# A change to a kernel

A Trainium2 kernel in raw Bass. Each change is traced through the code before it is run; then its result is given, and at the end why.

## The inputs

The reference program's inputs, by name, type and shape:

~~~text
x: float32 [4, 512, 256]
ctx_1024: float32 [4, 512, 256]
mask_BxS2_ff1: float32 [4, 512]
L0_xattn_wq: float32 [256, 256]
L0_xattn_wk: float32 [256, 256]
L0_xattn_wv: float32 [256, 256]
L0_xattn_ln_gamma: float32 [256]
L0_xattn_ln_beta: float32 [256]
L0_xattn_dense_w: float32 [256, 256]
L0_xattn_dense_b: float32 [256]
L0_ffn_gate_w: float32 [8, 256]
L0_ffn_w1: float32 [8, 1024, 256]
L0_ffn_w2: float32 [8, 256, 1024]
~~~

## The kernel

This version passes the check below. Parts that the changes do not touch are left out, as marked.

~~~python
from contextlib import ExitStack
import concourse.bass as bass
import numpy as np
from concourse import mybir
F32 = mybir.dt.float32
F16 = mybir.dt.float16
I32 = mybir.dt.int32
U32 = mybir.dt.uint32
ALU = mybir.AluOpType
ACT = mybir.ActivationFunctionType
AX = mybir.AxisListType
P = 128
B, S, D = 4, 512, 256
N = B * S
DC = D // P
H, DH = 16, 16
HPC = P // DH
E, F, TOPK = 8, 1024, 2
FC = F // P
NT = N // P
NH = S // H
NLT = P // NH
TPB = S // P
ST = N * TOPK // P + E - 1
UNIT = D * F // P
VA = P + 2
KVW = P + HPC
NORM1, NORM2 = 2.0 ** 11, 2.0 ** 15
GATE_UP = 2.0 ** 12
PAD = N
EPS_IN, EPS_LN, EPS_K = 1e-5, 1e-6, 1e-6
CONSTS = {}
# ... lines 33 to 38 left out
CW = _at
# ... lines 40 to 42 left out
    def put(name, value):
        a, b = CONSTS[name]
        c[:, a:b] = value
# ... lines 46 to 60 left out
def build(nc, xq, xr, ctxT, maskT, wq, wkv, wd, gamma, beta, gbT, bd, gw, w1, w2, consts, out):
    x2_rows = nc.dram_tensor("x2_rows", [N + P, 2 * D], F16).ap()
    with ExitStack() as stack:
        def sb(name, shape, dt=F32):
            return stack.enter_context(nc.sbuf_tensor(name, shape, dt))
        def sem(name):
            return stack.enter_context(nc.semaphore(name))
        bank = [stack.enter_context(nc.psum_tensor(f"bank{i}", [P, 512], F32)) for i in range(8)]
# ... lines 69 to 85 left out
        def const(name):
            a, b = CONSTS[name]
            return c_sb[:, a:b]
        ident = const("ident")
        x_sb = sb("x_sb", [P, NT, D])
        mask_sb = sb("mask_sb", [P, NT])
        masks_sb = sb("masks_sb", [P, NT, 2])
        ctx_sb = x_sb[:, 0:TPB, :].rearrange("p t (c n) -> p t c n", c=DC)
        kv_stat = sb("kv_stat", [P, 2, 2, 6])
        kv_mv = sb("kv_mv", [P, 2, 2, 2])
        kv_std = sb("kv_std", [P, 2, 2])
        kv_sc = sb("kv_sc", [P, 2, 2, 2])
        kv_rs, kv_nmr = kv_sc[:, :, 0], kv_sc[:, :, 1]
        v_sc = sb("v_sc", [P, 2, 2])
        work1 = sb("work1", [P, 6 * D + 2 * DC * VA + 224])
        k_n, k_g, kp_sb = (work1[:, i * 2 * D:(i + 1) * 2 * D].rearrange("p (a d) -> p a d", a=2) for i in range(3))
        va_sb = work1[:, 6 * D:6 * D + 2 * DC * VA].rearrange("p (a c n) -> p a c n", a=2, c=DC)
        kvg_sb = sb("kvg_sb", [P, DC, P])
        kvacc_sb = sb("kvacc_sb", [P, DC, VA])
        kvbd = sb("kvbd", [P, B, DC, KVW])
        x_stat = sb("x_stat", [P, 2, 6])
        x_mv1 = sb("x_mv1", [P, TPB, 2])
        x_mv = sb("x_mv", [P, NT, 2])
        x_std = sb("x_std", [P, NT])
        x_rs = sb("x_rs", [P, NT])
        def place(k):
            return w_sb[:, k + 1:k + 3].rearrange("p a (t d) -> p (a t) d", d=D)
        xq_sb = place(E + 2)
        att_sb = place(E + 4)
        heads_sb = place(E + 6)
        work = sb("work", [P, 9, 2, D])
        xn_sb, xT_sb, qn_sb, qr_sb, qpT_sb, head_sb, aT_sb, on_sb, x2T_sb = (work[:, i] for i in range(9))
        squares = work[:, 0:4].rearrange("p i a d -> p (i a d)")
        x1_sb, x2_sb = wkv_sb[:, 0].rearrange("p (a d) -> p a d", a=2), wkv_sb[:, 1].rearrange("p (a d) -> p a d", a=2)
        x2p_sb = vgb_sb[:, :, :, :].rearrange("p a c n -> p a (c n)").bitcast(F16)
        z_sb = sb("z_sb", [P, 2, H])
        stat = {k: sb(f"stat_{k}", [P, 2, 6]) for k in "qor"}
        mv = {k: sb(f"mv_{k}", [P, 2, 2]) for k in "qor"}
        std = {k: sb(f"std_{k}", [P, 2, 1]) for k in "qor"}
        rs = {k: sb(f"rs_{k}", [P, 2, 1]) for k in "qor"}
        nmr = {k: sb(f"nmr_{k}", [P, 2, 1]) for k in "qor"}
        lg_sb = sb("lg_sb", [P, 2, E])
        top_v = sb("top_v", [P, 2, 8])
        top_i = sb("top_i", [P, 2, 8], U32)
        carved = [0]
        def carve(*shape):
            size = int(np.prod(shape))
            a = carved[0]
            carved[0] += size
            names = "abc"[:len(shape)]
            spread = " ".join(names)
            return work1[:, a:a + size].rearrange(f"p ({spread}) -> p {spread}", **dict(zip(names, shape)))
        onehot = carve(TOPK * NT, E).rearrange("p (k t) e -> p k t e", k=TOPK)
        choice_v, choice_i = carve(TOPK, NT), carve(TOPK, NT)
        picked = carve(TOPK * NT, E)
        chosen = carve(NT, E)
        totT, incl, tiles_cmp, base = (carve(E, NT) for _ in range(4))
        pos = carve(NT, E)
        exp_cmp = carve(ST, E)
        gdiff = carve(3, NT)
        gate = carve(TOPK, NT)
        tiles_of = carve(E)
        ends = carve(E)
        starts = carve(E)
        dest = carve(TOPK * NT)
        dest_i = carve(TOPK * NT).bitcast(I32)
        tile_i = carve(TOPK * NT).bitcast(I32)
        row_i = carve(TOPK * NT).bitcast(I32)
        tile_f = carve(TOPK * NT)
        row_f = carve(TOPK * NT)
        gate_c = carve(TOPK * NT)
        load = carve(TOPK * NT * 3 // 2).bitcast(F16).rearrange("p (k a) -> p k a", a=3)
        used = work[:, :, :, :].rearrange("p i a d -> p (i a d)").bitcast(F16)
        pairs = TOPK * NT * ST
        in_tile = used[:, 0:pairs].rearrange("p (k s) -> p k s", s=ST)
        carry = used[:, pairs:4 * pairs].rearrange("p (k a s) -> p k a s", a=3, s=ST)
        in_row = x_sb[:, 0:TOPK * NT * P // (2 * D), :].rearrange("p t d -> p (t d)").bitcast(F16).rearrange(
            "p (k r) -> p k r", r=P)
        exp_f = carve(ST)
        exp_i = carve(ST).bitcast(I32)
        slot_f = carve(ST)
        slot_row = carve(ST).bitcast(U32)
        slot_gate = carve(ST)
        slot_scale = carve(ST)
        def lent(a, n, dt=F16):
            return x_sb[:, a:a + 2 * n].rearrange("p (u n) d -> p u (n d)", u=2).bitcast(dt)
        hT_sb, xg_sb, gT_sb, y_sb = lent(0, 2), lent(8, 1), lent(10, 1), lent(12, 1, F32)
        hidden_sb = x_sb[:, 4:8, :].rearrange("p a b -> p (a b)")
        row_sb = sb("row_sb", [P, 2, 1], U32)
        grow_sb = sb("grow_sb", [P, 2, 1], U32)
        zero_sb = sb("zero_sb", [P, D])
        kv_ps, kvacc_ps = bank[0:4], bank[4:6]
        xT_ps, q_ps, qT_ps, att_ps = bank[6], (bank[7], bank[2]), bank[0], bank[1]
        aT_ps, o_ps, x2T_ps, lg_ps = bank[4], (bank[5], bank[1]), bank[2], bank[3]
        within_ps, total_ps, slots_ps = bank[6], bank[7], bank[0]
        h_ps, hT_ps, gT_ps, y_ps = bank[0:2], bank[2:4], bank[4][:, :].bitcast(F16), bank[5:7]
        total_sq = {(0, E): bank[3], (E, 2 * E - 2): bank[6], (2 * E - 2, 2 * E): bank[3]}
        consts_in, wkv_in, ctx_in, x_in = sem("consts_in"), sem("wkv_in"), [sem(f"ctx_in{i}") for i in range(4)], sem("x_in")
        small_in, late_in = sem("small_in"), sem("late_in")
        w1_in, w2_in = [sem(f"w1_in{i}") for i in range(2)], [sem(f"w2_in{i}") for i in range(E)]
        sq_done, sqsum_done, root_done, pow_done, clamp_done, inv_done, scale_done = (
            sem(n) for n in ("sq_done", "sqsum_done", "root_done", "pow_done", "clamp_done", "inv_done", "scale_done"))
        scaled_done = sem("scaled_done")
        whi_done, wlo_done, ident16_done = sem("whi_done"), sem("wlo_done"), sem("ident16_done")
        kv_done, kvstat_1, kvstat_2, kvmv_1, kvmv_2, kvstd_done, kvrs_done, kvnmr_done = (
            sem(n) for n in ("kv_done", "kvstat_1", "kvstat_2", "kvmv_1", "kvmv_2", "kvstd_done", "kvrs_done", "kvnmr_done"))
        kn_done, vn_done, kvgamma_done, kvbeta_done = (sem(n) for n in ("kn_done", "vn_done", "kvgamma_done", "kvbeta_done"))
        kp_done, va_done, vmask_done, acc_done, mask2_done = (sem(n) for n in ("kp_done", "va_done", "vmask_done", "acc_done", "mask2_done"))
        acc_copied = sem("acc_copied")
        kvbd_done, kvsum_done, kvg_done, vsc_done, vgb_done = (
            sem(n) for n in ("kvbd_done", "kvsum_done", "kvg_done", "vsc_done", "vgb_done"))
        xb_done = sem("xb_done")
        xq_in, xstat_done, xmv_done, xmvcopy_done, xstd_done, xrs_done = (
            sem(n) for n in ("xq_in", "xstat_done", "xmv_done", "xmvcopy_done", "xstd_done", "xrs_done"))
        spread_in = [sem(f"spread_in{i}") for i in range(B)]
        xn_done, xTps_done, xT_done, q_done, qn_done, relu_q = (
            sem(n) for n in ("xn_done", "xTps_done", "xT_done", "q_done", "qn_done", "relu_q"))
        qTps_done, qpT_done, attps_done, den_done, z_done, att_done = (
            sem(n) for n in ("qTps_done", "qpT_done", "attps_done", "den_done", "z_done", "att_done"))
        head_done = sem("head_done")
        aTps_done, aT_done, o_done, on_done, ogamma_done, og_done = (
            sem(n) for n in ("aTps_done", "aT_done", "o_done", "on_done", "ogamma_done", "og_done"))
        x1_done, x2_done, x2Tps_done, x2T_done, lgps_done = (
            sem(n) for n in ("x1_done", "x2_done", "x2Tps_done", "x2T_done", "lgps_done"))
        x2hi_done, x2lo_done = sem("x2hi_done"), sem("x2lo_done")
        x1_stored, x2_stored = ([sem(f"{n}{i}") for i in range(2)] for n in ("x1_stored", "x2_stored"))
        lg_done, topv_done, topi_done, choicev_done, choicei_done = (
            sem(n) for n in ("lg_done", "topv_done", "topi_done", "choicev_done", "choicei_done"))
        stat_done = {k: sem(f"stat_done_{k}") for k in "qor"}
        mv_done = {k: sem(f"mv_done_{k}") for k in "qor"}
        std_done = {k: sem(f"std_done_{k}") for k in "qor"}
        rs_done = {k: sem(f"rs_done_{k}") for k in "qor"}
        nmr_done = {k: sem(f"nmr_done_{k}") for k in "qor"}
        slot_step, chosen_done, within_done, total_done, gdiff_done, gexp_done = (
            sem(n) for n in ("slot_step", "chosen_done", "within_done", "total_done", "gdiff_done", "gexp_done"))
        spread_done, slots_done, exp_done, slot_done, gate_done = (
            sem(n) for n in ("spread_done", "slots_done", "exp_done", "slot_done", "gate_done"))
        zero_done, zero_stored = sem("zero_done"), sem("zero_stored")
        gathered = [sem(f"gathered{i}") for i in range(2)]
        grow_done, row_done, gTps_done, gT_done, hps_done = (
            sem(n) for n in ("grow_done", "row_done", "gTps_done", "gT_done", "hps_done"))
        relu_done, hTps_done = sem("relu_done"), sem("hTps_done")
        hhi_done, hlo_done, yps_done, y_done, added, grow_first = (
            sem(n) for n in ("hhi_done", "hlo_done", "yps_done", "y_done", "added", "grow_first"))
        LAG2, LAG3 = 6, 8
        SMALL, LATE = 3, 5
        def wait(eng, s, count):
            if not isinstance(count, int) or count > 0:
                eng.wait_ge(s, count)
        def plain(eng, *needs):
            eng.wait_ge(consts_in, 16)
            for s, count in needs:
                wait(eng, s, count)
        def live(t, n):
            return not isinstance(t, int) or 0 <= t < n
        def col(t):
            return bass.DynSlice(t, 1)
        def behind(t, u, k):
            return t - k, (u - k) % TPB
        def batch_of(t, u):
            return t // TPB if isinstance(t, int) else (t - u) // TPB
        def unit(k):
            return w_sb[:, col(k + 1)].rearrange("p a n -> p (a n)")
        def split(k):
            both = w_sb[:, col(k)].rearrange("p a n -> p (a n)").bitcast(F16)
            return both[:, 0:UNIT], both[:, UNIT:2 * UNIT]
        HALF = UNIT // 2
        CONV2, CONV3 = 3, 9
        SQ3 = CONV3 - 2
        SPLIT = 2 * (2 * E - 2)
        def pass1(eng, step):
            for t in range(TPB):
                step(t, t)
            with eng.Fori(1, B) as b:
                for u in range(TPB):
                    step(b * TPB + u, u)
            for t in range(NT, NT + 4):
                step(t, t % TPB)
        def pass23(eng, step, lag):
            first = lag + 2
            for t in range(first):
                step(t, t % 2)
            with eng.Fori(first // 2, NT // 2) as i:
                for u in range(2):
                    step(i * 2 + u, u)
            for t in range(NT, NT + lag):
                step(t, t % 2)
        def pass4(eng, step):
            for j in range(2):
                step(j, j)
            with eng.Fori(1, (ST - 3) // 2) as i:
                for u in range(2):
                    step(i * 2 + u, u)
            for j in range((ST - 3) // 2 * 2, ST):
                step(j, j % 2)
        block = stack.enter_context(nc.Block())
        @block.sync
        def _(sp):
# ... lines 284 to 292 left out
            with sp.Fori(1, B) as b:
                for u in range(TPB):
                    t = b * TPB + u
                    sp.wait_ge(kv_done, t - (TPB - 1))
                    sp.dma_start(ctx_sb[:, u], ctxT[:, col(t)].rearrange("p a c n -> p (a c) n")).then_inc(ctx_in[u], 16)
                sp.wait_ge(xq_in, b * 16)
                here = bass.DynSlice(b * TPB, TPB)
                sp.dma_start(xq_sb[:, here], xq[:, here]).then_inc(xq_in, 16)
            for dst, src in ((wq_sb[:, :, :], wq), (gbT_sb[:, :, :], gbT), (wd_sb[:, :, :], wd), (gw_sb[:, :, :], gw),
# ... lines 302 to 308 left out
            def spread(b):
                sp.wait_ge(att_done, (b + 1) * TPB)
                for i in range(NLT):
                    sp.dma_start(heads_sb[b * NH:(b + 1) * NH, i::NLT, :],
                                 att_sb[i * NH:(i + 1) * NH, b * TPB:(b + 1) * TPB]).then_inc(spread_in[b], 16)
# ... lines 314 to 325 left out
            def step(t, u):
                s, us = t - 4, u
                if live(s, NT):
                    wait(sp, x1_done, s + 1)
                    sp.dma_start(out[bass.DynSlice(s * P, P), :], x1_sb[:, us]).then_inc(x1_stored[us], 16)
                s, us = t - 7, (u - 7) % 2
                if live(s, NT):
                    wait(sp, x2lo_done, s + 1)
                    sp.dma_start(x2_rows[bass.DynSlice(s * P, P), :], x2p_sb[:, us]).then_inc(x2_stored[us], 16)
                if isinstance(t, int) and t == NT + 1:
                    sp.wait_ge(head_done, NT)
                    for e in (6, 7):
# ... lines 338 to 340 left out
        def _(pe):
            def transpose(dst, src, chunks, done, eye=ident):
                for c in range(chunks):
                    last = nc.tensor.transpose(dst[:, c * P:(c + 1) * P], src[:, c * P:(c + 1) * P], eye)
                last.then_inc(done, 1)
            def add_squares(a, b):
                pe.wait_ge(sq_done, b + 1)
                nc.tensor.matmul(total_sq[a, b][:, 0:b - a], const("ones"), w_sq[:, a:b],
                                 start=True, stop=True).then_inc(sqsum_done, 1)
# ... lines 350 to 372 left out
            def step2(t, u):
# ... lines 374 to 379 left out
                if live(s, NT):
                    if isinstance(s, int) and s == 1:
                        pe.wait_ge(vn_done, NT)
                    wait(pe, xT_done, s + 1)
                    wait(pe, qn_done, s - 1)
                    for c in range(DC):
                        last = nc.tensor.matmul(q_ps[us][:, 0:D], xT_sb[:, us, c * P:(c + 1) * P], wq_sb[:, c, :],
                                                start=(c == 0), stop=(c == DC - 1))
                    last.then_inc(q_done, 1)
                s, us = t - 5, (u - 5) % 2
                if live(s, NT):
                    b = s // TPB
                    wait(pe, kvbd_done, (b + 1) * DC)
                    wait(pe, kvsum_done, (b + 1) * DC)
                    wait(pe, qpT_done, s + 1)
                    wait(pe, att_done, s)
                    batch = kvbd[:, col(b)].rearrange("p a c n -> p (a c) n")
                    for c in range(DC):
                        last = nc.tensor.matmul(att_ps[:, c * KVW:(c + 1) * KVW], qpT_sb[:, us, c * P:(c + 1) * P],
                                                batch[:, c, :], start=True, stop=True)
                    last.then_inc(attps_done, 1)
                if live(t, NT):
                    wait(pe, xn_done, t + 1)
                    wait(pe, xT_done, t)
                    transpose(xT_ps, xn_sb[:, u], DC, xTps_done)
                if isinstance(t, int) and t == CONV2 - 1:
                    add_squares(0, E)
            pass23(pe, step2, LAG2)
            pe.wait_ge(kvbd_done, DC * B)
            def step3(t, u):
                s, us = t - 6, u
                if live(s, NT):
                    wait(pe, x2_done, s + 1)
                    wait(pe, x2T_done, s)
                    transpose(x2T_ps, x2_sb[:, us], DC, x2Tps_done)
                if live(t, NT):
                    wait(pe, head_done, t + 1)
                    wait(pe, aT_done, t)
                    transpose(aT_ps, head_sb[:, u], DC, aTps_done)
                s, us = t - 7, (u - 7) % 2
                if live(s, NT):
                    wait(pe, x2T_done, s + 1)
                    wait(pe, lg_done, s)
                    for c in range(DC):
                        last = nc.tensor.matmul(lg_ps[:, 0:E], x2T_sb[:, us, c * P:(c + 1) * P], gw_sb[:, c, :],
                                                start=(c == 0), stop=(c == DC - 1))
                    last.then_inc(lgps_done, 1)
                s, us = t - 1, (u - 1) % 2
                if live(s, NT):
                    wait(pe, aT_done, s + 1)
                    wait(pe, on_done, s - 1)
                    for c in range(DC):
                        nc.tensor.matmul(o_ps[us][:, 0:D], aT_sb[:, us, c * P:(c + 1) * P], wd_sb[:, c, :],
                                         start=(c == 0), stop=False)
                    nc.tensor.matmul(o_ps[us][:, 0:D], const("ones")[0:1, :], bd_sb[0:1, :],
                                     start=False, stop=True).then_inc(o_done, 1)
                if isinstance(t, int) and t == CONV3 - 1:
                    add_squares(E, 2 * E - 2)
            pass23(pe, step3, LAG3)
            pe.wait_ge(chosen_done, 1)
            flat = chosen[:, :, :].rearrange("p t e -> p (t e)")
            nc.tensor.matmul(within_ps[:, 0:NT * E], const("tri"), flat, start=True, stop=True).then_inc(within_done, 1)
            nc.tensor.matmul(total_ps[:, 0:NT * E], const("ones"), flat, start=True, stop=True).then_inc(total_done, 1)
            add_squares(2 * E - 2, 2 * E)
            for k in range(TOPK * NT):
                if k % NT == 0:
                    pe.wait_ge(spread_done, k // NT + 1)
                last = nc.tensor.matmul(slots_ps[:, 0:3 * ST], in_row[:, k, :], carry[:, k].rearrange("p a s -> p (a s)"),
                                        start=(k == 0), stop=(k == TOPK * NT - 1))
            last.then_inc(slots_done, 1)
            pe.wait_ge(exp_done, 1)
            pe.wait_ge(slot_done, 1)
            pe.wait_ge(ident16_done, 1)
            pe.wait_ge(wlo_done, 2 * E)
            def rows_T(j, par):
                wait(pe, gathered[par], (j - par) * 8 + 16)
                wait(pe, gT_done, j)
                transpose(gT_ps, xg_sb[:, par], 2 * DC, gTps_done, ident16[:, :])
            def expert(j, layer):
                e = pe.value_load(exp_i[0:1, col(j)], min_val=0, max_val=E - 1)
                return split(layer * E + e)
            def products(dst, parts, first, last):
                (s_hi, s_lo), (m_hi, m_lo) = parts
                nc.tensor.matmul(dst, s_hi, m_hi, start=first, stop=False)
                nc.tensor.matmul(dst, s_hi, m_lo, start=False, stop=False)
                return nc.tensor.matmul(dst, s_lo, m_hi, start=False, stop=last)
            def layer1(j, par):
                w = expert(j, 0)
                wait(pe, gT_done, j + 1)
                for half in range(2):
                    wait(pe, relu_done, (j - 1) * 2 + half + 1)
                    for c in range(DC):
                        last = products(h_ps[half][:, :],
                                        ([gT_sb[:, par, (i * DC + c) * P:(i * DC + c + 1) * P] for i in range(2)],
                                         [part[:, c * F + half * 512:c * F + (half + 1) * 512] for part in w]),
                                        c == 0, c == DC - 1)
                    last.then_inc(hps_done, 1)
# ... lines 477 to 501 left out
        def _(act):
            def norm(dst, src, r, m, done):
                nc.scalar.activation(dst, src, ACT.Identity, bias=m, scale=r).then_inc(done, 1)
            def root(k, s, us, eps):
                wait(act, mv_done[k], s + 1)
                nc.scalar.activation(std[k][:, us], mv[k][:, us, 1:2], ACT.Sqrt, bias=const(eps)).then_inc(std_done[k], 1)
            def sum_squares(k, before, need, count, dst=squares):
                plain(act, (need, count), (sq_done, before))
                nc.scalar.activation(dst, unit(k), ACT.Square, accum_out=w_sq[:, col(k)]).then_inc(sq_done, 1)
            def roots(a, b, parts):
                act.wait_ge(sqsum_done, parts)
                nc.scalar.activation(w_root[:, a:b], total_sq[a, b][:, 0:b - a], ACT.Sqrt).then_inc(root_done, 1)
            def leading(k, half, count, scaled=False):
                a, b = half * HALF, (half + 1) * HALF
                if scaled:
                    plain(act, (scaled_done, (count + 1) // 2))
                    nc.scalar.copy(split(k)[0][:, a:b], unit(k)[:, a:b]).then_inc(whi_done, 1)
                else:
                    plain(act, (wlo_done, count - half))
                    nc.scalar.activation(split(k)[0][:, a:b], unit(k)[:, a:b], ACT.Copy,
                                         scale=w_scale[:, col(k)]).then_inc(whi_done, 1)
            act.wait_ge(consts_in, 16)
            def step1(t, u):
# ... lines 525 to 541 left out
                s, us = t - 3, (u - 3) % TPB
                if live(s, NT) and us == TPB - 1:
                    wait(act, acc_done, s + 1)
                    wait(act, kvbd_done, batch_of(s, us) * DC)
                    for c in range(DC):
                        nc.scalar.copy(kvacc_sb[:, c], kvacc_ps[c][:, 0:VA]).then_inc(acc_copied, 1)
                e, odd = (t - u) // 2 + u // 2, u // 2
                if u % 2 == 0 and live(e - 2, E - 1):
                    sum_squares(e - 2, (t - u - 2) // 2 + odd, w1_in[odd], (e - odd) * 16)
                if live(t, NT):
                    a, b = u % 2 * HALF, (u % 2 + 1) * HALF
                    act.dma_start(unit(e)[:, a:b], w1[:, col(e)].rearrange("p a n -> p (a n)")[:, a:b]).then_inc(w1_in[odd], 16)
            pass1(act, step1)
            act.wait_ge(late_in, 16 * LATE)
            act.wait_ge(xmvcopy_done, B)
            nc.scalar.activation(x_std[:, :], x_mv[:, :, 1], ACT.Sqrt, bias=const("eps_in")).then_inc(xstd_done, 1)
            def step2(t, u):
# ... lines 559 to 574 left out
                if live(s, NT):
                    root("q", s, us, "eps_ln")
                if isinstance(t, int) and t == CONV2 - 1:
                    sum_squares(E - 1, E, w1_in[1], 16 * E, w_sb[:, 0])
                    roots(0, E, 1)
                if isinstance(t, int) and t == CONV2:
                    act.wait_ge(scale_done, 1)
                i, half = t - CONV2, (u - CONV2) % 2
# ... lines 583 to 588 left out
            def step3(t, u):
                s, us = t - 1, (u - 1) % 2
                if live(s, NT):
                    wait(act, aTps_done, s + 1)
                    nc.scalar.copy(aT_sb[:, us], aT_ps[:, 0:D]).then_inc(aT_done, 1)
                s, us = t - 3, (u - 3) % 2
                if live(s, NT):
                    wait(act, nmr_done["o"], s + 1)
                    norm(on_sb[:, us], o_ps[us][:, 0:D], rs["o"][:, us], nmr["o"][:, us], on_done)
                s, us = t - 6, u
                if live(s, NT):
                    wait(act, x2_done, s + 1)
                    wait(act, x2_stored[us], (s - us) * 8)
                    nc.scalar.copy(x2p_sb[:, us, 0:D], x2_sb[:, us]).then_inc(x2hi_done, 1)
                    wait(act, x2Tps_done, s + 1)
                    wait(act, lgps_done, s - 1)
                    nc.scalar.copy(x2T_sb[:, us], x2T_ps[:, 0:D]).then_inc(x2T_done, 1)
                s, us = t - 2, u
                if live(s, NT):
                    root("o", s, us, "eps_ln")
                s, us = t - 4, u
                if live(s, NT):
                    root("r", s, us, "eps_in")
                if isinstance(t, int) and SQ3 <= t < CONV3:
                    e = 4 + t - SQ3
                    sum_squares(E + e, E + e + 1, w2_in[e], 16)
                if isinstance(t, int) and t == CONV3 - 1:
                    roots(E, 2 * E - 2, 2)
                    act.wait_ge(scale_done, 2)
                i, half = t - CONV3, (u - CONV3) % 2
                if live(i, 2 * E - 4):
                    leading(E + (i - half) // 2, half, 2 * E + i)
# ... lines 621 to 648 left out
            def gated(j, par):
                wait(act, yps_done, j + 1)
                wait(act, added, (j - 1) * 16)
                nc.scalar.mul(y_sb[:, par], y_ps[par][:, 0:D], slot_gate[:, col(j)]).then_inc(y_done, 1)
            pass4(act, step4)
            gated(ST - 1, (ST - 1) % 2)
        @block.gpsimd
        def _(pool):
            nc.gpsimd.memset(zero_sb[:, :], 0.0).then_inc(zero_done, 1)
            pool.wait_ge(small_in, 16 * SMALL)
            def step1(t, u):
                s, us = t - 1, (u - 1) % 2
                if live(s, NT):
                    wait(pool, kn_done, s + 1)
                    wait(pool, kp_done, s - 1)
                    nc.gpsimd.tensor_tensor(k_g[:, us], k_n[:, us], gamma_sb[:, :], ALU.mult).then_inc(kvgamma_done, 1)
                    wait(pool, kvgamma_done, s + 1)
                    nc.gpsimd.tensor_tensor(k_g[:, us], k_g[:, us], beta_sb[:, :], ALU.add).then_inc(kvbeta_done, 1)
            pass1(pool, step1)
            pool.wait_ge(x_in, 16)
            def step2(t, u):
                if live(t, NT):
                    row = x_sb[:, col(t)].rearrange("p a d -> p (a d)")
                    nc.gpsimd.tensor_tensor(row, row, beta_sb[:, :], ALU.add).then_inc(xb_done, 1)
                i, half = t - CONV2 + 1, (u - CONV2 + 1) % 2
                if isinstance(i, int) and i == 0:
                    pool.wait_ge(scale_done, 1)
                if half == 0 and live(i, 2 * E):
                    raw = unit(i // 2)[:, HALF:]
                    nc.gpsimd.tensor_tensor(raw, raw, w_scale[:, col(i // 2)].to_broadcast([P, HALF]), ALU.mult).then_inc(scaled_done, 1)
                i, half = t - CONV2 - 1, (u - CONV2 - 1) % 2
                if half == 1 and live(i, 2 * E):
                    k = (i - half) // 2
                    plain(pool, (whi_done, i + 1))
                    hi, lo = split(k)
                    nc.gpsimd.tensor_tensor(lo[:, HALF:], unit(k)[:, HALF:], hi[:, HALF:], ALU.subtract).then_inc(wlo_done, 1)
# ... lines 685 to 687 left out
            def step3(t, u):
                if live(t, NT):
                    wait(pool, aTps_done, t - 1)
                    nc.gpsimd.tensor_copy(head_sb[:, u].rearrange("p (n e) -> p n e", e=DH),
                                          heads_sb[:, :, bass.DynSlice(t * DH, DH)]).then_inc(head_done, 1)
                s, us = t - 3, (u - 3) % 2
                if live(s, NT):
                    wait(pool, on_done, s + 1)
                    nc.gpsimd.tensor_tensor(on_sb[:, us], on_sb[:, us], gamma_sb[:, :], ALU.mult).then_inc(og_done, 1)
                s, us = t - 6, u
                if live(s, NT):
                    wait(pool, x2hi_done, s + 1)
                    nc.gpsimd.tensor_tensor(x2p_sb[:, us, D:], x2_sb[:, us], x2p_sb[:, us, 0:D], ALU.subtract).then_inc(x2lo_done, 1)
# ... lines 701 to 710 left out
            def gather(j, par, copied, before):
                nc.gpsimd.tensor_copy(grow_sb[:, par], slot_row[:, col(j)]).then_inc(copied, 1)
                plain(pool, (copied, before))
                nc.gpsimd.indirect_dma_start(
                    out=xg_sb[:, par], out_offset=None, in_=x2_rows,
                    in_offset=bass.IndirectOffsetOnAxis(ap=grow_sb[:, par], axis=0)).then_inc(gathered[par], 16)
            def step4(j, par):
                if live(j + 3, ST):
                    wait(pool, gathered[1 - par], (j + 1) * 8 + 8 + 8 * par)
                    wait(pool, gTps_done, j + 2)
                    gather(j + 3, 1 - par, grow_done, j + 1)
                wait(pool, added, j * 16)
                nc.gpsimd.tensor_copy(row_sb[:, par], slot_row[:, col(j)]).then_inc(row_done, 1)
                plain(pool, (row_done, j + 1), (y_done, j + 1))
                nc.gpsimd.indirect_dma_start(
                    out=out, out_offset=bass.IndirectOffsetOnAxis(ap=row_sb[:, par], axis=0),
                    in_=y_sb[:, par], in_offset=None, compute_op=ALU.add).then_inc(added, 16)
            gather(0, 0, grow_first, 1)
# ... lines 729 to 735 left out
        def _(dve):
            def stats(k, s, us, src):
                nc.vector.bn_stats(stat[k][:, us], src).then_inc(stat_done[k], 1)
                plain(dve, (stat_done[k], s + 1))
                nc.vector.bn_aggr(mv[k][:, us], stat[k][:, us]).then_inc(mv_done[k], 1)
            def inverse(k, s, us, used):
                wait(dve, std_done[k], s + 1)
                if used is not None:
                    wait(dve, used, s - 1)
                nc.vector.reciprocal(rs[k][:, us], std[k][:, us]).then_inc(rs_done[k], 1)
            def shift(k, s, us):
                wait(dve, rs_done[k], s + 1)
                nc.vector.scalar_tensor_tensor(nmr[k][:, us], mv[k][:, us, 0:1], -1.0, rs[k][:, us],
                                               ALU.mult, ALU.mult).then_inc(nmr_done[k], 1)
            def scales(a, b, parts, norm):
                bits = w_root[:, a:b].bitcast(I32)
                dve.wait_ge(root_done, parts)
                nc.vector.tensor_scalar(bits, bits, 0x7F800000, None, ALU.bitwise_and).then_inc(pow_done, 1)
                dve.wait_ge(pow_done, parts)
                nc.vector.tensor_scalar(w_root[:, a:b], w_root[:, a:b], 2.0 ** -60, None, ALU.max).then_inc(clamp_done, 1)
                dve.wait_ge(clamp_done, parts)
                nc.vector.reciprocal(w_scale[:, a:b], w_root[:, a:b]).then_inc(inv_done, 1)
                dve.wait_ge(inv_done, parts)
                nc.vector.tensor_scalar(w_scale[:, a:b], w_scale[:, a:b], norm / 2, None, ALU.mult).then_inc(scale_done, 1)
            def rest(k, a, b, count):
                wait(dve, whi_done, count + 1)
                hi, lo = split(k)
                nc.vector.scalar_tensor_tensor(lo[:, a:b], unit(k)[:, a:b], w_scale[:, col(k)], hi[:, a:b],
                                               ALU.mult, ALU.subtract).then_inc(wlo_done, 1)
            dve.wait_ge(consts_in, 16)
# ... lines 766 to 774 left out
            def step1(t, u):
                par = u % 2
                r, ur = t - 1, (u - 1) % 2
                if live(t, NT):
                    wait(dve, kv_done, t + 1)
                    nc.vector.bn_stats(kv_stat[:, par, 0], kv_ps[u][:, 0:D]).then_inc(kvstat_1, 1)
                    nc.vector.bn_stats(kv_stat[:, par, 1], kv_ps[u][:, D:]).then_inc(kvstat_2, 1)
                    plain(dve, (kvstat_1, t + 1))
                    nc.vector.bn_aggr(kv_mv[:, par, 0], kv_stat[:, par, 0]).then_inc(kvmv_1, 1)
                if live(r, NT):
# ... lines 785 to 787 left out
                if live(t, NT):
                    plain(dve, (kvstat_2, t + 1))
                    nc.vector.bn_aggr(kv_mv[:, par, 1], kv_stat[:, par, 1]).then_inc(kvmv_2, 1)
                if live(r, NT):
# ... lines 792 to 795 left out
                if live(s, NT):
                    wait(dve, kvbeta_done, s + 1)
                    wait(dve, acc_done, s - 1)
                    nc.vector.tensor_scalar(kp_sb[:, us], k_g[:, us], 0.0, EPS_K, ALU.max, ALU.add).then_inc(kp_done, 1)
                if live(r, NT):
                    wait(dve, kvnmr_done, r + 1)
                    nc.vector.tensor_scalar(v_sc[:, ur], kv_sc[:, ur, :, 1], masks_sb[:, col(r), 1], None,
                                            ALU.mult).then_inc(vsc_done, 1)
                q, uq = t - 3, (u - 3) % TPB
                if live(q, NT):
                    if uq == 0:
                        wait(dve, xq_in, 16 * (q // TPB) + 16)
                    if uq == 0:
                        wait(dve, xmvcopy_done, q // TPB)
                    nc.vector.bn_stats(x_stat[:, uq % 2], xq_sb[:, col(q)].rearrange("p a d -> p (a d)")).then_inc(xstat_done, 1)
                if live(s, NT):
                    nc.vector.tensor_copy(va_sb[:, us, :, P:VA], masks_sb[:, col(s)].to_broadcast([P, DC, 2])).then_inc(vmask_done, 1)
                if live(q, NT):
                    plain(dve, (xstat_done, q + 1))
                    nc.vector.bn_aggr(x_mv1[:, uq], x_stat[:, uq % 2]).then_inc(xmv_done, 1)
                s, us = q, uq
                if live(s, NT) and us == TPB - 1:
                    wait(dve, xmv_done, s + 1)
                    nc.vector.tensor_copy(x_mv[:, bass.DynSlice(s - us, TPB)].rearrange("p a d -> p (a d)"),
                                          x_mv1[:, :, :].rearrange("p a d -> p (a d)")).then_inc(xmvcopy_done, 1)
                s, us = t - 4, u
                if live(s, NT) and us == TPB - 1:
                    wait(dve, acc_copied, (batch_of(s, us) + 1) * DC)
                    if isinstance(s, int) and s < TPB:
                        dve.wait_ge(vgb_done, 2 * DC)
                    batch = kvbd[:, col(batch_of(s, us))].rearrange("p a c n -> p (a c) n")
                    for c in range(DC):
                        nc.vector.tensor_tensor(kvg_sb[:, c], kvacc_sb[:, c, 0:P], vgamma_sb[:, c], ALU.mult).then_inc(kvg_done, 1)
# ... lines 829 to 837 left out
            def step2(t, u):
# ... lines 839 to 841 left out
                s, us = t - 5, (u - 5) % 2
                if live(s, NT):
                    wait(dve, relu_q, (s + 1) * DC)
                    nc.vector.tensor_scalar(qpT_sb[:, us], qr_sb[:, us], EPS_K, None, ALU.add).then_inc(qpT_done, 1)
                s, us = t - 6, u
                if live(s, NT):
                    wait(dve, attps_done, s + 1)
                    both = att_ps[:, 0:DC * KVW].rearrange("p (c n) -> p c n", c=DC)
                    z = z_sb[:, us].rearrange("p (c h) -> p c h", c=DC)
                    nc.vector.tensor_scalar(z, both[:, :, P:KVW], EPS_K, None, ALU.add).then_inc(den_done, 1)
                if live(r, NT):
                    shift("q", r, ur)
                if live(s, NT):
                    wait(dve, den_done, s + 1)
                    nc.vector.reciprocal(z_sb[:, us], z_sb[:, us]).then_inc(z_done, 1)
                if live(t, NT):
                    wait(dve, xTps_done, t - 1)
                    nc.vector.tensor_scalar(xn_sb[:, u], xq_sb[:, col(t)].rearrange("p a d -> p (a d)"), x_mv[:, col(t), 0],
                                            x_rs[:, col(t)], ALU.subtract, ALU.mult).then_inc(xn_done, 1)
                if live(s, NT):
                    wait(dve, z_done, s + 1)
                    rows = att_sb[:, col(s)].rearrange("p a d -> p (a d)")
                    for c in range(DC):
                        last = nc.vector.tensor_tensor(
                            rows[:, c * P:(c + 1) * P].rearrange("p (h e) -> p h e", h=HPC),
                            both[:, c, 0:P].rearrange("p (h e) -> p h e", h=HPC),
                            z[:, c, :].unsqueeze(2).to_broadcast([P, HPC, DH]), ALU.mult)
                    last.then_inc(att_done, 1)
                s, us = t - 2, u
                if live(s, NT):
                    wait(dve, q_done, s + 1)
                    stats("q", s, us, q_ps[us][:, 0:D])
                if isinstance(t, int) and t == CONV2:
                    scales(0, E, 1, NORM1)
                i, half = t - CONV2 - 1, (u - CONV2 - 1) % 2
                if half == 0 and live(i, 2 * E):
                    rest((i - half) // 2, 0, HALF, i)
            pass23(dve, step2, LAG2)
            dve.wait_ge(xb_done, NT)
            def step3(t, u):
                r, ur = t - 3, (u - 3) % 2
                s, us = t - 5, (u - 5) % 2
                if live(r, NT):
                    inverse("o", r, ur, None)
                if live(s, NT):
                    inverse("r", s, us, None)
                if live(r, NT):
                    shift("o", r, ur)
                if live(s, NT):
                    shift("r", s, us)
                    wait(dve, x2lo_done, s - 1)
                    wait(dve, x2Tps_done, s - 1)
                    nc.vector.tensor_scalar(x2_sb[:, us], x1_sb[:, us], mv["r"][:, us, 0:1], rs["r"][:, us],
                                            ALU.subtract, ALU.mult).then_inc(x2_done, 1)
                s, us = t - 8, u
                if live(s, NT):
                    wait(dve, lgps_done, s + 1)
                    nc.vector.tensor_copy(lg_sb[:, us], lg_ps[:, 0:E]).then_inc(lg_done, 1)
                s, us = t - 4, u
                if live(s, NT):
                    wait(dve, og_done, s + 1)
                    wait(dve, x1_stored[us], (s - us) * 8)
                    nc.vector.tensor_tensor(x1_sb[:, us], on_sb[:, us], x_sb[:, col(s)].rearrange("p a d -> p (a d)"),
                                            ALU.add).then_inc(x1_done, 1)
                s, us = t - 2, u
                if live(s, NT):
                    wait(dve, o_done, s + 1)
                    stats("o", s, us, o_ps[us][:, 0:D])
                s, us = t - 8, u
                if live(s, NT):
                    plain(dve, (lg_done, s + 1))
                    nc.vector.max(top_v[:, us], lg_sb[:, us]).then_inc(topv_done, 1)
                s, us = t - 4, u
                if live(s, NT):
                    wait(dve, x1_done, s + 1)
                    stats("r", s, us, x1_sb[:, us])
                s, us = t - 8, u
                if live(s, NT):
                    plain(dve, (topv_done, s + 1))
                    nc.vector.max_index(top_i[:, us], top_v[:, us], lg_sb[:, us]).then_inc(topi_done, 1)
                    nc.vector.tensor_copy(choice_v[:, :, col(s)].rearrange("p k a -> p (k a)"), top_v[:, us, 0:TOPK]).then_inc(choicev_done, 1)
                    wait(dve, topi_done, s + 1)
                    nc.vector.tensor_copy(choice_i[:, :, col(s)].rearrange("p k a -> p (k a)"), top_i[:, us, 0:TOPK]).then_inc(choicei_done, 1)
                if isinstance(t, int) and t == CONV3 - 1:
                    scales(E, 2 * E - 2, 2, NORM2)
                i, half = t - CONV3 - 1, (u - CONV3 - 1) % 2
                if live(i, 2 * E - 4):
                    rest(E + (i - half) // 2, half * HALF, (half + 1) * HALF, 2 * E + i)
            pass23(dve, step3, LAG3)
            steps = [0]
            def chain(ins):
                steps[0] += 1
                ins.then_inc(slot_step, 1)
                dve.wait_ge(slot_step, steps[0])
            tt, ts = nc.vector.tensor_tensor, nc.vector.tensor_scalar
            dve.wait_ge(choicev_done, NT)
            dve.wait_ge(choicei_done, NT)
            experts = const("iota_e").unsqueeze(1)
            for k in range(TOPK):
                chain(tt(onehot[:, k], choice_i[:, k].unsqueeze(2).to_broadcast([P, NT, E]),
                         experts.to_broadcast([P, NT, E]), ALU.is_equal))
            tt(chosen[:, :, :], onehot[:, 0], onehot[:, 1], ALU.add).then_inc(chosen_done, 1)
            tt(gdiff[:, 0], choice_v[:, 1], choice_v[:, 0], ALU.subtract).then_inc(gdiff_done, 1)
            dve.wait_ge(total_done, 1)
            chain(nc.vector.tensor_copy(totT[:, :, :], total_ps[:, 0:NT * E].rearrange("p (t e) -> p e t", e=E)))
            chain(nc.vector.tensor_tensor_scan(incl[:, :, :].rearrange("p e t -> p (e t)"), const("restart"),
                                               totT[:, :, :].rearrange("p e t -> p (e t)"), 0.0, ALU.mult, ALU.add))
            chain(tt(tiles_cmp[:, :, :], incl[:, :, NT - 1:NT].to_broadcast([P, E, NT]),
                     const("fill").unsqueeze(1).to_broadcast([P, E, NT]), ALU.is_gt))
            chain(nc.vector.tensor_reduce(tiles_of[:, :], tiles_cmp[:, :, :], AX.X, ALU.add))
            chain(nc.vector.tensor_tensor_scan(ends[:, :], const("ones")[:, 0:E], tiles_of[:, :], 0.0, ALU.mult, ALU.add))
            chain(tt(starts[:, :], ends[:, :], tiles_of[:, :], ALU.subtract))
            chain(tt(base[:, :, :], incl[:, :, :], totT[:, :, :], ALU.subtract))
            chain(nc.vector.scalar_tensor_tensor(base[:, :, :], starts[:, :].unsqueeze(2).to_broadcast([P, E, NT]), float(P),
                                                 base[:, :, :], ALU.mult, ALU.add))
            dve.wait_ge(within_done, 1)
            chain(tt(pos[:, :, :], within_ps[:, 0:NT * E].rearrange("p (t e) -> p t e", e=E),
                     base[:, :, :].rearrange("p e t -> p t e"), ALU.add))
            for k in range(TOPK):
                chain(tt(picked[:, k * NT:(k + 1) * NT], onehot[:, k], pos[:, :, :], ALU.mult))
            chain(nc.vector.tensor_reduce(dest[:, :], picked[:, :, :], AX.X, ALU.add))
            chain(nc.vector.tensor_copy(dest_i[:, :], dest[:, :]))
            chain(ts(tile_i[:, :], dest_i[:, :], P.bit_length() - 1, None, ALU.logical_shift_right))
            chain(ts(row_i[:, :], dest_i[:, :], P - 1, None, ALU.bitwise_and))
            chain(nc.vector.tensor_copy(tile_f[:, :], tile_i[:, :]))
            chain(nc.vector.tensor_copy(row_f[:, :], row_i[:, :]))
            dve.wait_ge(gexp_done, 1)
            chain(ts(gdiff[:, 2], gdiff[:, 1], 1.0, None, ALU.add))
            chain(nc.vector.reciprocal(gate[:, 0], gdiff[:, 2]))
            chain(tt(gate[:, 1], gate[:, 0], gdiff[:, 1], ALU.mult))
            for k in range(TOPK):
                a, b = k * NT, (k + 1) * NT
                chain(ts(load[:, a:b, 0], const("token"), 1.0, None, ALU.add))
            chain(ts(gate_c[:, :], gate[:, :, :].rearrange("p k t -> p (k t)"), GATE_UP, None, ALU.mult))
            chain(nc.vector.tensor_copy(load[:, :, 1], gate_c[:, :]))
            chain(tt(load[:, :, 2], gate_c[:, :], load[:, :, 1], ALU.subtract))
            scales(2 * E - 2, 2 * E, 3, NORM2)
            for k in range(TOPK):
                a, b = k * NT, (k + 1) * NT
                chain(tt(in_row[:, a:b, :], row_f[:, a:b].unsqueeze(2).to_broadcast([P, NT, P]),
# ... lines 982 to 1004 left out
            def rows_out(j, par):
                wait(dve, gTps_done, j + 1)
                if live(j - 2, ST):
                    wait(dve, hps_done, (j - 2) * 2 + 2)
                nc.vector.tensor_copy(gT_sb[:, par], gT_ps[:, 0:2 * D]).then_inc(gT_done, 1)
            def step4(j, par):
                for half in range(2):
                    a, b = half * 512, (half + 1) * 512
                    wait(dve, hhi_done, j * 2 + half + 1)
                    nc.vector.tensor_tensor(hT_sb[:, 1, a:b], hT_ps[half][:, :], hT_sb[:, 0, a:b], ALU.subtract).then_inc(hlo_done, 1)
                if live(j + 2, ST):
                    rows_out(j + 2, par)
# ... lines 1017 to 1019 left out
def kernel(x, ctx_1024, mask_BxS2_ff1, L0_xattn_wq, L0_xattn_wk, L0_xattn_wv, L0_xattn_ln_gamma, L0_xattn_ln_beta,
# ... lines 1021 to 1023 left out
    def chunked(w):
        return np.asarray(w).reshape(DC, P, -1).transpose(1, 0, 2)
# ... lines 1026 to 1045 left out
    args = [nc.dram_tensor(name, a.shape, F32, kind="ExternalInput").ap() for name, a in arrays.items()]
    out = nc.dram_tensor("out", [N + P, D], F32, kind="ExternalOutput").ap()
# ... lines 1048 to 1052 left out
~~~

## The check

Each version is built for the chip and then run in the instruction-level simulator with its race detector on. The run must end, and the outputs must be finite and agree with the reference within bounds. A version can fail by a data race, a semaphore race, a deadlock, NaN or inf, wrong values, a read of memory that it has not written, or a refusal by the build. The simulator fills memory that was never written with NaN and refuses most reads of bytes that still belong to an earlier tile.

## Change 1, to the kernel above

~~~diff
--- before.py
+++ after.py
@@ -124,7 +124,6 @@
         std = {k: sb(f"std_{k}", [P, 2, 1]) for k in "qor"}
         rs = {k: sb(f"rs_{k}", [P, 2, 1]) for k in "qor"}
         nmr = {k: sb(f"nmr_{k}", [P, 2, 1]) for k in "qor"}
-        lg_sb = sb("lg_sb", [P, 2, E])
         top_v = sb("top_v", [P, 2, 8])
         top_i = sb("top_i", [P, 2, 8], U32)
         carved = [0]
@@ -209,8 +208,8 @@
             sem(n) for n in ("x1_done", "x2_done", "x2Tps_done", "x2T_done", "lgps_done"))
         x2hi_done, x2lo_done = sem("x2hi_done"), sem("x2lo_done")
         x1_stored, x2_stored = ([sem(f"{n}{i}") for i in range(2)] for n in ("x1_stored", "x2_stored"))
-        lg_done, topv_done, topi_done, choicev_done, choicei_done = (
-            sem(n) for n in ("lg_done", "topv_done", "topi_done", "choicev_done", "choicei_done"))
+        topv_done, topi_done, choicev_done, choicei_done = (
+            sem(n) for n in ("topv_done", "topi_done", "choicev_done", "choicei_done"))
         stat_done = {k: sem(f"stat_done_{k}") for k in "qor"}
         mv_done = {k: sem(f"mv_done_{k}") for k in "qor"}
         std_done = {k: sem(f"std_done_{k}") for k in "qor"}
@@ -419,7 +418,7 @@
                 s, us = t - 7, (u - 7) % 2
                 if live(s, NT):
                     wait(pe, x2T_done, s + 1)
-                    wait(pe, lg_done, s)
+                    wait(pe, topi_done, s)
                     for c in range(DC):
                         last = nc.tensor.matmul(lg_ps[:, 0:E], x2T_sb[:, us, c * P:(c + 1) * P], gw_sb[:, c, :],
                                                 start=(c == 0), stop=(c == DC - 1))
@@ -879,6 +878,9 @@
             pass23(dve, step2, LAG2)
             dve.wait_ge(xb_done, NT)
             def step3(t, u):
+                s, us = t - 8, u
+                if live(s, NT):
+                    wait(dve, lgps_done, s + 1)
                 r, ur = t - 3, (u - 3) % 2
                 s, us = t - 5, (u - 5) % 2
                 if live(r, NT):
@@ -887,16 +889,14 @@
                     inverse("r", s, us, None)
                 if live(r, NT):
                     shift("o", r, ur)
-                if live(s, NT):
-                    shift("r", s, us)
                     wait(dve, x2lo_done, s - 1)
                     wait(dve, x2Tps_done, s - 1)
                     nc.vector.tensor_scalar(x2_sb[:, us], x1_sb[:, us], mv["r"][:, us, 0:1], rs["r"][:, us],
                                             ALU.subtract, ALU.mult).then_inc(x2_done, 1)
                 s, us = t - 8, u
                 if live(s, NT):
-                    wait(dve, lgps_done, s + 1)
-                    nc.vector.tensor_copy(lg_sb[:, us], lg_ps[:, 0:E]).then_inc(lg_done, 1)
+                    plain(dve)
+                    nc.vector.max(top_v[:, us], lg_ps[:, 0:E]).then_inc(topv_done, 1)
                 s, us = t - 4, u
                 if live(s, NT):
                     wait(dve, og_done, s + 1)
@@ -909,19 +909,18 @@
                     stats("o", s, us, o_ps[us][:, 0:D])
                 s, us = t - 8, u
                 if live(s, NT):
-                    plain(dve, (lg_done, s + 1))
-                    nc.vector.max(top_v[:, us], lg_sb[:, us]).then_inc(topv_done, 1)
+                    plain(dve, (topv_done, s + 1))
+                    nc.vector.max_index(top_i[:, us], top_v[:, us], lg_ps[:, 0:E]).then_inc(topi_done, 1)
                 s, us = t - 4, u
                 if live(s, NT):
                     wait(dve, x1_done, s + 1)
                     stats("r", s, us, x1_sb[:, us])
                 s, us = t - 8, u
-                if live(s, NT):
-                    plain(dve, (topv_done, s + 1))
-                    nc.vector.max_index(top_i[:, us], top_v[:, us], lg_sb[:, us]).then_inc(topi_done, 1)
-                    nc.vector.tensor_copy(choice_v[:, :, col(s)].rearrange("p k a -> p (k a)"), top_v[:, us, 0:TOPK]).then_inc(choicev_done, 1)
+                if live(s, NT) and us == 1:
+                    pair = bass.DynSlice(s - 1, 2)
+                    nc.vector.tensor_copy(choice_v[:, :, pair], top_v[:, :, 0:TOPK].rearrange("p t k -> p k t")).then_inc(choicev_done, 1)
                     wait(dve, topi_done, s + 1)
-                    nc.vector.tensor_copy(choice_i[:, :, col(s)].rearrange("p k a -> p (k a)"), top_i[:, us, 0:TOPK]).then_inc(choicei_done, 1)
+                    nc.vector.tensor_copy(choice_i[:, :, pair], top_i[:, :, 0:TOPK].rearrange("p t k -> p k t")).then_inc(choicei_done, 1)
                 if isinstance(t, int) and t == CONV3 - 1:
                     scales(E, 2 * E - 2, 2, NORM2)
                 i, half = t - CONV3 - 1, (u - CONV3 - 1) % 2
@@ -934,8 +933,8 @@
                 ins.then_inc(slot_step, 1)
                 dve.wait_ge(slot_step, steps[0])
             tt, ts = nc.vector.tensor_tensor, nc.vector.tensor_scalar
-            dve.wait_ge(choicev_done, NT)
-            dve.wait_ge(choicei_done, NT)
+            dve.wait_ge(choicev_done, NT // 2)
+            dve.wait_ge(choicei_done, NT // 2)
             experts = const("iota_e").unsqueeze(1)
             for k in range(TOPK):
                 chain(tt(onehot[:, k], choice_i[:, k].unsqueeze(2).to_broadcast([P, NT, E]),
~~~

### Trace

1. The hunks in order:
   - `lg_sb` (SBUF, [P, 2, E]) goes.
   - The semaphore `lg_done` goes.
   - In `step3` on the PE, the wait before the logits matmul into `lg_ps` (`bank[3]`) becomes `topi_done, s`.
   - DVE `step3` gains `wait(dve, lgps_done, s + 1)` at its top, with s = t-8.
   - The lines `if live(s, NT):` and `shift("r", s, us)` go. The two waits and the `x2_sb` `tensor_scalar` after them stay.
   - The copy out of `lg_ps` goes, and `max` reads `lg_ps` directly into `top_v`.
   - `max_index` moves up and reads `lg_ps`.
   - `choice_v` and `choice_i` are copied once per pair of tiles, when `us == 1`.
   - The two final waits become `NT // 2`.

2. Does anything still use the removed names? The printed readers and writers of `lg_sb` and `lg_done` were the copy, `max`, `max_index` and the PE wait, and the diff changes all of them. Within the printed lines this closes.

3. Can the PE overwrite logits still being read? The matmul for s waits `topi_done, s`, which counts `max_index` for tiles 0 to s-1. `max_index` follows `topv_done, s + 1`, so both PSUM reads of the previous tile are complete. At s = 0 the count is zero and no wait is issued. The middle squares sum uses `bank[6]`. The last uses `bank[3]`, but only after `chosen_done`, behind the choice copies. This bank is ordered.

4. Does the earlier `lgps_done` wait make a cycle? At DVE t = 8 it needs the first logits. The PE issues them in its step 7, after `x2T_done` 1 from ACT step 6. ACT step 6 needs `nmr["o"]` 4, supplied by DVE step 6, and PE step 7 needs `x2_done` 2. The matmul for s = 1 in PE step 8 needs `topi_done` 1 from DVE step 8, which does not wait for s = 1. No cycle appears.

5. Are the new operands legal? `max` and `max_index` each take one PSUM tensor of eight fp32 values, and `top_v` is in SBUF. The Trainium skill's PSUM page lets VectorE read PSUM at element alignment, with at most one tensor input from there. This meets that rule.

6. Do the paired choices cover every tile? Since s = t-8 and us = u, `us == 1` occurs at s = 1, 3, ..., 15, which gives eight copies. `pair` starts at s-1, so the slices are 0:2 through 14:16. `top_v[:, :, 0:TOPK].rearrange("p t k -> p k t")` matches `choice_v[:, :, pair]` at [P, 2, 2]. The count `NT // 2` is 8. Both slots of `top_v` are complete at `topv_done, s + 1`, and `topi_done, s + 1` covers `top_i`. The counts agree.

7. The removed block took its guard with it. The new text is:
   `if live(r, NT):` / `shift("o", r, ur)` / `wait(dve, x2lo_done, s - 1)` / `wait(dve, x2Tps_done, s - 1)` / `nc.vector.tensor_scalar(x2_sb[:, us], x1_sb[:, us], mv["r"][:, us, 0:1], rs["r"][:, us], ...)`.
   Here r = t-3 but s = t-5. The `x2_sb` instruction is now governed by the liveness of r, not of s.

8. First trips, with `pass23` and `LAG3` = 8, so that t = 0 to 9 are Python ints:
   - At t = 0 to 2, r is negative and nothing is issued.
   - At t = 3, u = 1: r = 0 is live, s = -2, us = (1 - 5) % 2 = 0. Both waits get count -3 and `wait` drops them. The instruction is issued on slot 0.
   - At t = 4: s = -1, us = 1, and it is issued again.
   - At t = 5: s = 0, us = 0, the first intended tile.

9. Who wrote the operands at t = 3? `x1_sb` is a view of `wkv_sb[:, 0]`, the weights buffer, so aliasing may give it old contents. `mv["r"]` and `rs["r"]` are their own buffers: `mv = {k: sb(f"mv_{k}", [P, 2, 2]) for k in "qor"}` and likewise `rs`. The writer of `mv["r"]` is `stats("r", s, us, x1_sb[:, us])` under s = t-4, first reached at t = 4 and later in the body. The writer of `rs["r"]` is `inverse("r", s, us, None)` under s = t-5, first reached at t = 5. The calls for "q" and "o" fill differently named buffers. At t = 3 neither scalar operand has been written, and the simulator has NaN in both. At t = 4, slot 1 is equally unwritten, since `stats` at t = 4 fills slot 0 afterwards.

10. Can another line hold this instruction back? `shift("o", ...)` before it waits `rs_done["o"]`, which concerns only the o statistics. Nothing waits for an r statistic. The read of unwritten bytes is in program order on one queue and occurs on every schedule.

11. Later consequences. The instruction still runs sixteen times, for t = 3 to 18, so s spans -2 to 13. Tiles 14 and 15 never get their `x2_sb`, and `x2_done` runs two ahead. At PE t = 6, `wait(pe, x2_done, s + 1)` asks for 1, which the t = 3 write already supplied. The DVE rewrites slot 0 at t = 5 while the PE may read it: a data race, one tile later.

12. A further loss: `shift("r", ...)` held `wait(dve, rs_done[k], s + 1)`. From t = 5 the `x2_sb` instruction reads `rs["r"]` after the reciprocal with no wait on its completion. The Trainium skill's VectorE page warns that a same-engine read of a just-written per-partition scalar can be stale without a semaphore, though it also reports that one intervening DVE op removed it in measurements. Here `shift("o")` intervenes, but its wait names only the o reciprocal. The order is not stated by a semaphore.

13. Middle and last trips: at t = 12 r and s are both within range, so only the missing wait and the shifted counts matter. At t = 19 r = 16 is not live, and tile 14 is skipped without stopping the other engines: PE, ACT and Pool wait for at most 16 and receive 16. No hang follows from these lines.

14. Ranking: the read of `mv["r"]` and `rs["r"]` at t = 3 is certain and comes before the unordered accesses at t = 5 and later. The races rank behind it. The forecast is a failure on reading statistics that no instruction has yet written, with NaN reported on the way as the nearest alternative.

Verdict before the run: it reads memory that it has not written, or goes out of bounds (chance of passing: 2 in 100).

### Result

The version read memory that it had not written, or went out of bounds.

~~~text
RuntimeError: Attempt to read data for sbuf tensor mv_r (id: 46) accessed memory that's uninitialized
~~~

## Trying a fix

Steps 7 to 9 found this: `mv_r` in the message is the buffer of `mv["r"]`, read by the `x2_sb` instruction at t = 3. The repair must restore the guard on s = t-5 and, for step 12, the `rs_done["r"]` wait inside `shift("r", s, us)`.

~~~diff
--- before.py
+++ after.py
@@ -890,4 +890,6 @@
                 if live(r, NT):
                     shift("o", r, ur)
+                if live(s, NT):
+                    shift("r", s, us)
                     wait(dve, x2lo_done, s - 1)
                     wait(dve, x2Tps_done, s - 1)
~~~

The `x2_sb` write again starts at t = 5 and covers tiles 0 to 15, after `stats` and `inverse` for the same tile and behind the `rs_done["r"]` wait. The direct reads of `lg_ps` and the paired choices stay. They now run for the first time: `topi_done` orders the bank, eight copies give the final counts, and the early `lgps_done` wait closes no cycle. The small risk left is the two-tile access pattern or an operand rule. Chance of passing: 91 in 100.

The patched version failed with a data race.

~~~text
RaceCondition: Single-core race (core 0)
WRITE(top_v) without proper synchronization with prior op READ(top_v) which is DVE instruction #601, but this WRITE is only synchronized with DVE instructions through #600.
Prior Instruction I-5034 : DVE TensorCopy out=[dt.float32@work1_set+268:[[2280, 128], [16, 2], [1, 2]]] in=[dt.float32@top_v_set:[[16, 128], [1, 2], [8, 2]]]  update:S[choicev_done]++1
Current Instruction I-5041 : DVE Max wait:S[consts_in]>=16 out=[dt.float32@top_v_set:[[16, 128], [1, 8]]] in=[dt.float32@bank3_set:[[512, 128], [1, 8]]]  update:S[topv_done]++1
~~~

### A second try, on top of the first

The first try's fault is gone, and one that it hid now shows. I-5034 is the paired copy into `choice_v`, DVE #601: it reads both slots of `top_v`. I-5041 is the next `max`, which writes one slot and waits only for `consts_in`. The latest wait on DVE work, likely `topi_done, s + 1`, covers #600 alone. Before the change the `lg_done` wait, on a copy issued after the choice copies, covered them; `plain(dve)` dropped it. The repair needs `choicev_done` at (s - us) // 2 before `max`: 1 for s = 2 and 3, and 0, thus no wait, for s = 0 and 1. `top_i` needs nothing more: `max_index` waits for `topv_done`, whose `max` follows the `choice_i` copy in the queue.

~~~diff
--- before.py
+++ after.py
@@ -898,5 +898,5 @@
                 s, us = t - 8, u
                 if live(s, NT):
-                    plain(dve)
+                    plain(dve, (choicev_done, (s - us) // 2))
                     nc.vector.max(top_v[:, us], lg_ps[:, 0:E]).then_inc(topv_done, 1)
                 s, us = t - 4, u
~~~

Each `max` now follows the completion of every earlier paired `choice_v` copy, so neither slot of `top_v` is rewritten under its reader. The count is reached by copies issued earlier on the same queue, so no deadlock arises, and later increments are ordered after the wait. In the loop s - us is i * 2 - 8, a division like the one in `batch_of`. A further overlap that the `lg_done` wait used to cover is the remaining risk. Chance of passing: 89 in 100.

The patched version passed the check.

The pass confirms both patches together; the patched version was not run on a chip. It cures the fault and adds no more order than needed: `topi_done` and `topv_done` already cover `top_i`. The new wait orders something new only once. The message's output offset 268 is column 12 of `choice_v`, which starts at 256, so the copy is that of tiles 12 and 13, and the racing `max` is that of tile 14 at t = 22. For the even tiles 2 to 12, the waits on `rs_done` inside `shift` at t = 10 to 20 already follow a reciprocal issued after the copy, and for an odd tile the `topv_done` wait of the tile before does the same. It gives up one part of the change, because `shift("r", s, us)` is back although no printed line reads `nmr["r"]`. The first forecast named the two-tile access pattern and missed the reuse of `top_v`.

## Why change 1 failed

The deciding rule, that a guard must test the index its body uses, comes from the code; the refusal of the read comes from the simulator. Before the change, `if live(s, NT):` held the `x2_sb` instruction back until t = 5, and `shift` waited for the reciprocal.

The second rule comes from the race detector: issue order on the DVE queue does not count as completion, so a slot that the DVE reads may be rewritten by it only after a wait or an explicit drain that covers its last reader. The wait on the `lg_ps` copy had given that cover for `top_v`. The paired copy is issued after `max_index`'s wait on `topv_done`. At t = 22 neither `shift` is live any more, so after the copy of tiles 12 and 13 nothing before the next `max` waits for that copy or for a later DVE instruction.

A chip would be harmed by the first fault too (not run). The instruction goes out for s = -2 to 13, so tiles 14 and 15 never get their `x2_sb`, and `x2_done` runs two counts ahead of its consumers.

The trace in hindsight. The forecast was right, and by the real cause: steps 7, 8 and 9 found it, and their numbers hold on a recount.

Step 6 checked the coverage, shapes and counts of the paired copies, but not when a slot of `top_v` may be written again. The first try's run showed that race once the early read was gone.

The race of step 11 and the missing `rs["r"]` wait of step 12 were not met in a run of their own. The patched version has neither: the guard realigns `x2_done`, and the restored `shift("r", s, us)` waits for the reciprocal. Step 9 left the old contents of `x1_sb` open, since its allocation is left out, but nothing rested on that.

To carry over. When a change removes a call together with the `if live(...)` line above it, recompute at the first trips which guard now governs the remaining lines and whether it tests the same shifted index. List the waits that each removed call or copy issued or allowed, and ask which later rewrite of a buffer they ordered.
